# A change to a kernel

A Trainium2 kernel in raw Bass. Each change is traced through the code before it is run; then its result is given, and at the end why.

## The inputs

From the reference program:

~~~python
kernel_name = 'mk_gnn_preln_d4_gnn_r64_111ab1'
~~~

The reference program's inputs, by name, type and shape:

~~~text
x: float32 [100000, 64]
src: int32 [50000]
dst: int32 [50000]
edge_type_16: int32 [50000]
L0_gnn_weight: float32 [16, 64, 64]
L1_gnn_Wl: float32 [3, 64, 64]
L1_gnn_Wr: float32 [3, 64, 64]
L1_gnn_b: float32 [3, 64]
L2_gnn_weight1: float32 [64, 64]
L2_gnn_weight2: float32 [64, 64]
L3_gnn_Wl1: float32 [128, 64]
L3_gnn_bl1: float32 [128]
L3_gnn_Wr1: float32 [128, 64]
L3_gnn_br1: float32 [128]
L3_gnn_att1: float32 [4, 32]
L3_gnn_bias1: float32 [128]
L3_gnn_Wl2: float32 [64, 128]
L3_gnn_bl2: float32 [64]
L3_gnn_Wr2: float32 [64, 128]
L3_gnn_br2: float32 [64]
L3_gnn_att2: float32 [1, 64]
L3_gnn_bias2: float32 [64]
~~~

## The kernel

This version passes the check below. Parts that the changes do not touch are left out, as marked.

~~~python
from contextlib import ExitStack
import numpy as np
import concourse.bass as bass
from concourse import mybir
ALU = mybir.AluOpType
ACT = mybir.ActivationFunctionType
F32 = mybir.dt.float32
F16 = mybir.dt.float16
I32 = mybir.dt.int32
AX_X = mybir.AxisListType.X
P = 128
N = 100000
E = 50000
D = 64
D2 = 2 * D
C = 28
CHUNKS = 14
TURNS = CHUNKS // 2
TILES = C * CHUNKS
ROWS = P * TILES
G4 = 4
GROUPS = C // G4
PC = 14
PCHUNKS = TILES // PC
# ... lines 25 to 44 left out
 MISS, SCR, CNT_C) = range(18)
IX_FT, IX_FTG, IX_LASTQ, IX_LAST, IX_OUT, IX_FT4, IX_LAST4, NEG = range(8)
class Chain:
    def __init__(self, eng, sem):
        self.eng, self.sem, self.n = eng, sem, 0
    def reset(self):
        if self.n:
            self.eng.wait_ge(self.sem, 1)
        self.eng.sem_clear(self.sem)
        self.n = 0
# ... lines 55 to 58 left out
def build_program(nc, x, src, dst, etype, w0, wl, wr, wb, w1, w2, gwl1, gbl1, gwr1, gbr1, gatt1, gbias1,
                  gwl2, gbl2, gwr2, gbr2, gatt2, gbias2, out):
    with ExitStack() as ctx:
        def sb(name, shape, dt=F32):
            return ctx.enter_context(nc.sbuf_tensor(name, shape, dt))
        def dram(name, shape, dt=F32):
# ... lines 65 to 70 left out
        states = [dram(f"states{k}", [2 * ROWS, D]) for k in range(3)] + [dram("states3", [3 * ROWS, D])]
# ... lines 72 to 86 left out
        same, tail, rest = edges("same"), edges("tail"), edges("rest")
        first_seg, last_seg, first_tail = edges("first_seg"), edges("last_seg"), edges("first_tail")
        inv_in, rs_in, rs_src, rs_dst = edges("inv_in"), edges("rs_in"), edges("rs_src"), edges("rs_dst")
        etf = edges("etf")
        tmp = edges("tmp")
        srci, dsti = edges("srci", I32), edges("dsti", I32)
# ... lines 93 to 95 left out
        G = sb("G", [P, 2, C * D])
        XB = sb("XB", [P, 2, C * D])
        HH = sb("HH", [P, 2, C * D2])
        R = sb("R", [P, 2, C * D2])
# ... lines 100 to 106 left out
        st = sb("st", [P, 4, C])
# ... lines 108 to 137 left out
        def sem(name):
            return ctx.enter_context(nc.semaphore(name))
# ... lines 140 to 149 left out
        s_rscaled = sem("second_operands_scaled")
# ... lines 151 to 155 left out
        g_flat, x_flat = (t.rearrange("p b n -> p (b n)") for t in (G[:], XB[:]))
# ... lines 157 to 171 left out
        s_ld, s_st = [sem("loaded0"), sem("loaded1")], [sem("stored0"), sem("stored1")]
        s_res = [sem("residual_loaded0"), sem("residual_loaded1")]
        s_turned, s_copied = sem("groups_transposed"), sem("transposed_copied")
# ... lines 175 to 181 stand in the diff
        s_exp, s_elu = sem("exponentials_made"), sem("elu_made")
        s_sums, s_leaky, s_scored = sem("score_sums_copied"), sem("leaky_made"), sem("groups_scored")
        s_sm = sem("softmax_step")
        s_flags, s_scaled = sem("scan_flags_made"), sem("scaled_rows_made")
        HC = D2 // 2 * C
        FEATS = R[:, 0, :].rearrange("p (f t) -> p f t", t=C)
        FLAGS = [R[:, 1, k * HC:(k + 1) * HC].rearrange("p (f t) -> p f t", t=C) for k in range(2)]
# ... lines 189 to 193 left out
        s_left = sem("left_halves_copied")
# ... lines 195 to 208 left out
        CD = C * D
        ALL = GROUPS * CHUNKS
        def edge_units(v):
            made = [("step0", v), ("back2", v - 3)], [("step1", v - 1), ("sum", v - 1), ("back1", v - 2)], [("step2", v - 2), ("back0", v - 1)]
# ... lines 213 to 235 left out
        NW = NC * D
# ... lines 237 to 245 left out
        def node_units(v):
            made = [("turn", v), ("step0", v - 1), ("step1", v - 2), ("step2", v - 3), ("back", v - 4)]
            return [(stage, w) for stage, w in made if 0 <= w < NGROUPS]
# ... lines 249 to 253 left out
        NEAR = [G[:, 0, :], G[:, 1, :], HH[:, 0, CD:], HH[:, 1, CD:]]
# ... lines 255 to 257 left out
        BANKS = 8
# ... lines 259 to 265 left out
        counts, before = {}, {}
        def plan(phase, **adds):
            for name, n in adds.items():
                before[phase, name] = counts.get(name, 0)
                counts[name] = counts.get(name, 0) + n
        plan("prep", patch=16, carry=1, ln=1)
# ... lines 272 to 281 stand in the diff
        plan("sum2", ld=2 * TURNS * 16, st=TURNS * 16, scan=CHUNKS, ready=CHUNKS, carry=1, patch=32, patched=16)
        BAR = {name: n for n, name in enumerate(["setup", "bins", "edges", "prep"])}
        for name in LAYERS:
            BAR[name] = len(BAR)
            BAR[name + " patch"] = len(BAR)
        for name in ("att1", "soft1", "sum1", "sum1 patch", "att2", "soft2", "sum2", "sum2 patch"):
            BAR[name] = len(BAR)
        AHEAD = 2
        XL = [t.rearrange("p b n -> p (b n)") for t in (G[:], XB[:])]
        def chunk(t, c, width):
            return t[:, bass.ds(c * width, width)]
        def over(ap, n):
            return ap.unsqueeze(2).broadcast_to([ap.shape[0], ap.shape[1], n])
        def cut(ap, n=D):
            return ap.rearrange("p (m n) -> p m n", n=n)
# ... lines 297 to 311 left out
        def _(sp):
# ... lines 313 to 390 left out
            for name in s_kept:
                for b in range(2):
                    sp.wait_ge(s_kept[name][b], 16 * TURNS)
# ... lines 394 to 400 left out
            def layer_streams(phase, late, stores, finished, c_of=lambda i: i):
                def load_late(i, it, b):
                    for to, of in late(c_of(i), b):
                        sp.dma_start(to, of).then_inc(s_ld[b], 16)
                def store(i, it, b):
# ... lines 406 to 408 left out
                    sp.wait_ge(s_st[b], before[phase, "st"] + 16 * len(stores(0, 0)) * (it + 1))
# ... lines 410 to 417 left out
            def products_out(phase):
                def wait(i, b):
                    sp.wait_ge(s_out, before[phase, "group"] + AHEAD + GROUPS * (i + 1))
                return wait
            def chunk_done(phase):
                def wait(i, b):
                    sp.wait_ge(s_done, before[phase, "done"] + 1 + i)
# ... lines 425 to 427 left out
            def layer_program(k, layer):
                normed = k >= 2
                kept = 1 + normed
                def right_in(i, b):
                    sp.dma_start(cut(HH[:, b, :], D2)[:, :, D:], cut(chunk(table[k], i, CD))).then_inc(s_ld[b], 16)
# ... lines 433 to 438 left out
                def stored(b, turns):
                    sp.wait_ge(s_st[b], before[layer, "st"] + 16 * kept * turns)
                def body(i, b, last_it, first=False, more=True):
                    sp.wait_ge(s_scan, before[layer, "scan"] + 1 + i)
                    sp.dma_start(chunk(total[k + 1], i, CD), R[:, b, 0:CD]).then_inc(s_tot[b], 16)
                    if normed and not first:
                        sp.wait_ge(s_done, before[layer, "done"] + i)
                        states_out(i - 1, 1 - b)
                    if more:
                        sp.wait_ge(s_copied, before[layer, "group"] + GROUPS * (i + 1))
                        right_in(i + 2, b)
                    if not normed:
                        sp.wait_ge(s_out, before[layer, "group"] + AHEAD + GROUPS * (i + 1))
# ... lines 452 to 466 left out
                if normed:
                    sp.wait_ge(s_done, before[layer, "done"] + CHUNKS)
                    states_out(CHUNKS - 1, 1)
                for b in range(2):
                    sp.wait_ge(s_tot[b], before[layer, "tot"] + 16 * (TURNS + 1))
# ... lines 472 to 477 left out
            def att1_states(i, b):
                sp.dma_start(XB[:, b, :], chunk(table[4], i * (-1) + (CHUNKS - 1), CD)).then_inc(s_ld[b], 16)
            def att1_turn(i, it, b, more=True):
                if more:
                    sp.wait_ge(s_ready, before["att1", "ready"] + 1 + i)
# ... lines 483 to 488 left out
            for b in range(2):
                att1_turn(CHUNKS - 2 + b, None, b, more=False)
                sp.wait_ge(s_st[b], before["att1", "st"] + 16 * TURNS)
            barrier()
            barrier()
            def load_sums(i, b):
                sp.dma_start(XL[b], chunk(xl1, i, 2 * CD)).then_inc(s_ld[b], 16)
            def sums(i, it, b, more=True):
                if more:
                    sp.wait_ge(s_scan, before["sum1", "scan"] + 1 + i)
                    load_sums(i + 2, b)
                sp.wait_ge(s_ready, before["sum1", "ready"] + 1 + i)
                sp.dma_start(chunk(total_g1, i, 2 * CD), HH[:, b, :]).then_inc(s_st[b], 16)
# ... lines 502 to 507 left out
            for b in range(2):
                sums(CHUNKS - 2 + b, TURNS - 1, b, more=False)
                sp.wait_ge(s_rows[b], 32 * (TURNS + 1))
                sp.wait_ge(s_st[b], before["sum1", "st"] + 16 * TURNS)
# ... lines 512 to 523 left out
            def dst_rows(i, b):
                sp.dma_start(XB[:, b, :], chunk(table_r2, CHUNKS - 1 - i, CD)).then_inc(s_ld[b], 16)
# ... lines 526 to 529 left out
            for i in range(CHUNKS):
                for j in range(4):
                    node_slot(4 * i + j)
                sp.wait_ge(s_done, before["att2", "done"] + 1 + i)
# ... lines 534 to 542 left out
            def scattered(i, b):
                sp.wait_ge(s_ready, before["sum2", "ready"] + 1 + i)
# ... lines 545 to 552 left out
        def _(pool):
            step = Chain(pool, chp)
            pool.memset(dsti[:], PAD).then_inc(s_fill, 1)
            pool.memset(srci[:], PAD).then_inc(s_fill, 1)
# ... lines 557 to 569 left out
            def gather(to, table_, idx, bound, signal):
                return pool.indirect_dma_start(to, None, table_, bass.IndirectOffsetOnAxis(ap=idx, axis=0),
                                               bounds_check=bound, oob_is_err=False).then_inc(signal, 16)
# ... lines 573 to 589 left out
            with pool.If(disorder > 0):
# ... lines 591 to 595 left out
                with pool.Fori(0, BITS) as bit:
# ... lines 597 to 611 left out
                    with pool.Fori(0, TURNS) as it:
                        for b in range(2):
# ... lines 614 to 621 left out
                            pool.wait_ge(s_place[b], bit * (TURNS * 16 * C) + it * (16 * C) + 16 * C)
# ... lines 623 to 632 left out
            for turn in range(2 * PCHUNKS):
                b, idx = turn % 2, (srci, dsti)[turn // PCHUNKS]
                if turn >= 2:
                    pool.wait_ge(s_pst[b], 16 * (turn // 2))
                for j in range(PC):
                    at = turn % PCHUNKS * PC + j
                    gather(PG[:, b, j * D:(j + 1) * D], x, idx[:, at:at + 1], N - 1, s_pg[b])
# ... lines 640 to 645 left out
            for t in range(TILES):
                gather(INFO[:, t, :], node_info, srcq[:, t:t + 1], P * LOB * HI - 1, s_infog)
            pool.wait_ge(s_infog, 16 * TILES)
            gather(PG[:, 0, 0:2], node_info, colsi[:, IX_LASTQ:IX_LASTQ + 1], P * LOB * HI - 1, s_patch)
# ... lines 650 to 653 left out
            def gathers(phase, table_, idx, free):
                for i in range(CHUNKS):
                    b = i % 2
                    if i >= 2:
# ... lines 658 to 664 stand in the diff
            at_tail, to_tail, last_tail = colsi[:, IX_FTG:IX_FTG + 1], colsi[:, IX_FT:IX_FT + 1], colsi[:, IX_LAST:IX_LAST + 1]
            to_tail4, last_tail4 = colsi[:, IX_FT4:IX_FT4 + 1], colsi[:, IX_LAST4:IX_LAST4 + 1]
            after("prep")
            gather(XB[:, 0, 0:D], by_row(resid[0]), at_tail, ROWS - 1, s_first)
            pool.wait_ge(s_fnorm, 1)
            scatter(O[:, 0, 0:D], states[0], to_tail, ROWS - 1, s_fput)
            scatter(XB[:, 0, 0:D], by_row(resid[0]), to_tail, ROWS - 1, s_fput)
            pool.wait_ge(s_fput, 32)
            for k, layer in enumerate(LAYERS):
                normed = k >= 2
                after(layer)
                gathers(layer, states[k][0:2 * ROWS, :], srcq, lambda i, it, b: pool.wait_ge(s_scan, before[layer, "scan"] - 1 + i))
                after(layer + " patch")
                gather(R[:, 0, 0:D], by_row(total[k + 1]), at_tail, ROWS - 1, s_patch)
                gather(HH[:, 0, D:D2], states[k][0:2 * ROWS, :], at_tail, ROWS - 1, s_patch)
                if normed:
                    gather(XB[:, 0, 0:D], by_row(resid[k - 2]), at_tail, ROWS - 1, s_patch)
                    pool.wait_ge(s_done, before[layer, "done"] + CHUNKS + 1)
                else:
                    pool.wait_ge(s_out, before[layer, "group"] + AHEAD + GROUPS * CHUNKS + 1)
                if k < 3:
                    scatter(O[:, 0, 0:D], states[k + 1], to_tail, ROWS - 1, s_patched)
                else:
                    scatter(O[:, 0, 0:D], states[3], to_tail4, 3 * ROWS - 1, s_patched)
                if normed:
# ... lines 690 to 696 stand in the diff
            scatter(O[:, 0, 0:D], states_l2, to_tail, ROWS - 1, s_patched)
            scatter(O[:, 0, C * D:C * D + D], by_row(table_r2), to_tail, ROWS - 1, s_patched)
            after("att2")
            gather(VB[:], by_row(table_r2), last_tail, ROWS - 1, s_patch)
            for i in range(CHUNKS):
# ... lines 702 to 704 left out
                for j in range(C):
                    gather(NEAR[i % 4][:, j * D:(j + 1) * D], states_l2, dsti[:, at + j:at + j + 1], ROWS, s_near[i % 4])
            after("sum2")
            for i in range(CHUNKS):
                b = i % 2
                pool.wait_ge(s_ready, before["sum2", "ready"] + 1 + i)
                for j in range(C):
                    scatter(O[:, b, j * D:(j + 1) * D], out, dstq[:, i * C + j:i * C + j + 1], N - 1, s_sc[b])
            after("sum2 patch")
            gather(R[:, 0, 0:D], by_row(total_g2), at_tail, ROWS - 1, s_patch)
            gather(XB[:, 0, 0:D], by_row(resid[2]), at_tail, ROWS - 1, s_patch)
# ... lines 716 to 719 left out
        def _(dve):
# ... lines 721 to 723 left out
            def col(k):
                return cols[:, k:k + 1]
# ... lines 726 to 915 left out
            def norm(x_in, h_out, n, ln, parts=P):
# ... lines 917 to 920 left out
                tt(xc, cut(x_in), over(mean, D), ALU.subtract).then_inc(s_xc, 1)
                dve.wait_ge(s_sq, ln)
                dve.tensor_reduce(var, sq, AX_X, ALU.add).then_inc(s_var, 1)
                dve.wait_ge(s_std, ln)
                step(dve.reciprocal(inv, dev))
                return dve.scalar_tensor_tensor(out=cut(h_out), in0=xc, scalar=0.0, in1=over(inv, D), op0=ALU.max, op1=ALU.mult)
            def scans(out_, in_, flags, initial, width, n=C, backward=False):
                order = slice(None, None, -1) if backward else slice(None)
                for f in range(width) if isinstance(width, int) else width:
                    last = dve.tensor_tensor_scan(out=out_[:, order, f], data0=flags[:, order], data1=in_[:, order, f],
                                                  initial=initial[:, f:f + 1], op0=ALU.mult, op1=ALU.add)
                return last
            def wait_done(phase, i):
                dve.wait_ge(s_done, before[phase, "done"] + 1 + i)
# ... lines 935 to 950 left out
            def masks(u):
                dve.wait_ge(s_at, u + 1)
                for half in range(2):
                    if u:
                        dve.wait_ge(s_mhalf, 2 * u - 1 + half)
# ... lines 956 to 960 left out
            def sum_messages(i, fs):
# ... lines 962 to 967 left out
                if fs.stop == D:
                    step(last)
                    cast(LAST[b], R[:, b, 2 * CD - D:]).then_inc(s_escan, 1)
# ... lines 971 to 973 left out
            def add_x_of_dst(i):
                dve.wait_ge(s_xd, 16 * (i + 1))
                dve.wait_ge(s_escan, i + 1)
                tt(XD, XD, R[:, i % 2, CD:], ALU.add).then_inc(s_added, 1)
# ... lines 978 to 1036 left out
            step(cast(srci[:], EE[:, 3, :]))
# ... lines 1038 to 1047 left out
            norm(XB[:, 0, 0:D], O[:, 0, 0:D], 1, before["prep", "ln"] + 1).then_inc(s_fnorm, 1)
            dve.wait_ge(s_patch, 16)
            step(ts(cols[:, SCR:SCR + 1], PG[:, 0, 0:1], 1.0, 0.0, ALU.subtract, ALU.max))
            step(cast(coli(IX_LAST), cols[:, SCR:SCR + 1]))
            step(ts(cols[:, MISS:MISS + 1], cols[:, SCR:SCR + 1], float(2 * ROWS), None, ALU.add))
            cast(coli(IX_LAST4), cols[:, MISS:MISS + 1]).then_inc(s_last, 1)
            dve.wait_ge(s_prep, 2)
            step(dve.reciprocal(rs_src[:], rs_src[:]))
            step(ts(col(SCR), col(SCR), 1.0, -1.0, ALU.min, ALU.add))
            tt(col(SCR), col(SCR), bias1c[:], ALU.max).then_inc(s_prep, 1)
            dve.wait_ge(s_carry, before["prep", "carry"] + 1)
            step(cast(cut(XC[:]), PS[:, 3, 0:D].unsqueeze(1).broadcast_to([P, C, D])))
            dve.nop().then_inc(s_prep, 1)
            barrier()
# ... lines 1062 to 1077 stand in the diff
                step(tt(XB[:, b, :], XB[:, b, :], O[:, b, 0:CD], ALU.add))
                for j in range(C):
                    last = dve.bn_stats(RSTATS[:, j, :], XB[:, b, j * D:(j + 1) * D])
                step(last)
# ... lines 1082 to 1088 left out
                dve.wait_ge(s_done, before[layer, "done"] + i)
                step(dve.reciprocal(inv, dev))
                dve.scalar_tensor_tensor(out=shift, in0=total_, scalar=-0.5, in1=inv, op0=ALU.mult, op1=ALU.mult).then_inc(s_scales, 1)
            def new_first(layer):
                o, xb = O[:, 0, 0:D], XB[:, 0, 0:D]
                step(tt(xb, xb, o, ALU.add))
                norm(xb, o, 1, before[layer, "ln"] + 1).then_inc(s_done, 1)
            for b in range(2):
# ... lines 1097 to 1118 stand in the diff
                    new_states(k, layer, i, b)
                def source_hots(i):
                    for h in range(2):
                        step(cast(HOT_AT[h], EE[:, 8:10, bass.ds(i * (2 * HOT_COLS) + (k * 2 * HOT_BATCHES + h) * HOT_COLS, HOT_COLS)]))
# ... lines 1123 to 1127 left out
                if k == 2:
                    dve.wait_ge(s_counted, 4 * HOT_BATCHES + AHEAD + 1)
                    ts(SRC_P, PS[:, 0, 0:TILES], 1.0, None, ALU.max).then_inc(s_deg, 1)
                    dve.wait_ge(s_deg, 2)
                    step.reset()
                    step(dve.reciprocal(rs_dst[:], rs_dst[:]))
# ... lines 1134 to 1144 stand in the diff
                        turn(2 * it + 2, it + 1, 0, it)
                    turn(CHUNKS - 1, TURNS - 1, 1, TURNS - 1)
                    step.reset()
# ... lines 1148 to 1163 stand in the diff
                barrier()
            def softmax(heads, X, Y, Z, at):
                pen_f, pen_b, pen = O[:, 0, 0:TILES], O[:, 0, TILES:2 * TILES], O[:, 0, 2 * TILES:3 * TILES]
                step(ts(pen_f, same[:], BIG, -BIG, ALU.mult, ALU.add))
# ... lines 1168 to 1174 left out
                row = lambda k: rowz[0:heads, k, :]
                step(cast(rowz[0:heads, 4:6, :].rearrange("h k p -> h (k p)"), PS[0:heads, 0, 0:2 * P]))
                step(dve.tensor_tensor_scan(out=row(6), data0=row(0), data1=row(4), initial=-BIG, op0=ALU.add, op1=ALU.max))
                step(dve.tensor_tensor_scan(out=row(7)[:, ::-1], data0=row(1)[:, ::-1], data1=row(5)[:, ::-1], initial=-BIG, op0=ALU.add, op1=ALU.max))
                step(dve.memset(rowz[0:heads, 4:6, :], -BIG))
                step(tt(row(4)[:, 1:], row(6)[:, 0:P - 1], row(2)[:, 1:], ALU.add))
                tt(row(5)[:, 0:P - 1], row(7)[:, 1:], row(3)[:, 0:P - 1], ALU.add).then_inc(s_sm, 1)
# ... lines 1182 to 1203 left out
            dve.wait_ge(s_patch, before["att1", "patch"] + 16)
            step(cast(HH[:, 1, D:D2], VB[:]))
            def spread(phase, i, it, b, to, initial):
                dve.wait_ge(s_ld[b], before[phase, "ld"] + 16 * (it + 1))
# ... lines 1208 to 1211 left out
            def operands1(i, it, b):
                step.reset()
                spread("att1", i, it, b, halves(b, C)[1], HH[:, 1 - b, D:D2]).then_inc(s_ready, 1)
                dve.wait_ge(s_ready, before["att1", "ready"] + 1 + i)
                step(dve.memset(col(SCR), 0.0))
            def scores1(i, it, b):
                dve.wait_ge(s_st[b], before["att1", "st"] + 16 * it)
# ... lines 1219 to 1243 left out
            def weighted(i, b, between=None):
                step.reset()
                dve.wait_ge(s_ld[b], before["sum1", "ld"] + 16 * (i // 2 + 1))
# ... lines 1247 to 1258 left out
                for h in range(2):
                    last = dve.tensor_tensor_scan(out=R[:, 0, h * HC:(h + 1) * HC], data0=FLAGS[i % 2].rearrange("p f t -> p (f t)"),
                                                  data1=PARTS[h].rearrange("p f t -> p (f t)"), initial=0.0, op0=ALU.mult, op1=ALU.add)
                    if h:
                        last.then_inc(s_scan, 1)
                    if between:
                        between(range(2, 4) if h == 0 else range(4, 6))
                if i >= 2:
                    dve.wait_ge(s_st[b], before["sum1", "st"] + 16 * (i // 2))
                dve.wait_ge(s_scan, before["sum1", "scan"] + 1 + i)
                for h in range(2):
                    last = tt(halves_of(HH[:, b, :], h), turned_of(FEATS[:, h * D:(h + 1) * D, :]), per_head(Ec, h), ALU.mult)
                last.then_inc(s_ready, 1)
                if between:
                    between(range(6, 7))
            def elu(i, b, g, n=G4):
# ... lines 1275 to 1278 left out
                dve.wait_ge(s_mult, before["sum1", "group"] + GROUPS * i + g + 1)
                dve.scalar_tensor_tensor(out=AT[:, k, 0:n * P], in0=PS[:, 4 + k, 0:n * P], scalar=bias1c[:], in1=SX[:, k, 0:n * P],
                                         op0=ALU.add, op1=ALU.max).then_inc(s_elu, 1)
            def elus(i, b):
                def some(groups):
# ... lines 1284 to 1297 left out
            dve.wait_ge(s_patch, before["sum1", "patch"] + 16)
            dve.wait_ge(s_carry, before["sum1", "carry"] + 1)
            step(tt(cut(R[:, 0, 0:D2], D2 // HEADS), cut(PS[:, 3, 0:D2], D2 // HEADS), over(tz[:, 5, :], D2 // HEADS), ALU.mult))
            tt(HH[:, 0, 0:D2], HH[:, 0, 0:D2], R[:, 0, 0:D2], ALU.add).then_inc(s_ready, 1)
            elu(CHUNKS, 0, 0, 1)
            barrier()
            dve.wait_ge(s_patch, before["att2", "patch"] + 16)
# ... lines 1305 to 1339 left out
            def scores2(i, b):
# ... lines 1341 to 1343 left out
                dve.wait_ge(s_ld[b], before["att2", "ld"] + 16 * (i // 2 + 1))
# ... lines 1345 to 1361 left out
                dve.tensor_reduce(Eb[:, 0, at], cut(two), AX_X, ALU.add).then_inc(s_done, 1)
# ... lines 1363 to 1373 left out
            def weighted2(i, it, b):
                step.reset()
                dve.wait_ge(s_ld[b], before["sum2", "ld"] + 32 * (it + 1))
                at = bass.ds(i * C, C)
                step(tt(cut(G[:, b, :]), cut(G[:, b, :]), over(Eb[:, 0, at], D), ALU.mult))
                scans(cut(R[:, b, 0:CD]), cut(G[:, b, :]), same[:, at], R[:, 1 - b, CD - D:CD], D).then_inc(s_scan, 1)
                dve.wait_ge(s_scan, before["sum2", "scan"] + 1 + i)
                result(R[:, b, 0:CD], O[:, b, 0:CD], XB[:, b, :], C, over(Ec[:, 0, at], D)).then_inc(s_ready, 1)
# ... lines 1382 to 1384 left out
            dve.wait_ge(s_patch, before["sum2", "patch"] + 32)
            dve.wait_ge(s_carry, before["sum2", "carry"] + 1)
            step(tt(R[:, 0, 0:D], R[:, 0, 0:D], PS[:, 3, 0:D], ALU.add))
            result(R[:, 0, 0:D], O[:, 0, 0:D], XB[:, 0, 0:D], 1, over(tz[:, 5, 0:1], D)).then_inc(s_sm, 1)
            barrier()
        @block.tensor
        def _(pe):
# ... lines 1392 to 1403 left out
            pe.matmul(PS[:, 3, 0:1], CARRY[:], inv_in[:, TILES - 1:TILES], start=True, stop=True).then_inc(s_trans, 1)
# ... lines 1405 to 1442 left out
            def messages(u, half):
                pe.wait_ge(s_mask, 2 * u + half + 1)
# ... lines 1445 to 1492 left out
            pe.matmul(PS[:, 5, 0:D], CARRY[:], LAST[1], start=True, stop=True).then_inc(s_ecarry, 1)
            barrier()
            pe.wait_ge(s_prep, 3)
# ... lines 1496 to 1502 stand in the diff
                for q in range(n):
                    last = pe.transpose(PS[:, 4 + k, q * P:(q + 1) * P], HH[:, b, (g * G4 + q) * D2:(g * G4 + q + 1) * D2], ident[:])
                last.then_inc(s_turned, 1)
            def multiply(phase, i, b, g, weights, bias, width, n=G4, to_bank=None, ready=None):
                k = (g + b * GROUPS) % 2
                at = before[phase, "group"] + GROUPS * i + g
                if ready is None:
                    pe.wait_ge(s_copied, before[phase, "group"] + GROUPS * i + g + 1)
                else:
                    pe.wait_ge(*ready(i, g))
                pe.wait_ge(s_out, at + 1)
                if bias is not None:
                    pe.matmul(cut(PS[:, 6 + k, 0:n * width], width), ones[:], bias.unsqueeze(1).broadcast_to([1, n, width]), start=True, stop=False, skip_group_check=True)
# ... lines 1516 to 1518 left out
                if width == D2:
                    last = pe.matmul(cut(PS[:, 6 + k, 0:n * D2], D2)[:, :, D:], ones[:], BG2[:, D:].unsqueeze(1).broadcast_to([1, n, D]), start=False,
                                     stop=True, skip_group_check=True)
                last.then_inc(s_mult, 1)
            def products(phase, *how, **more):
                def body(i, it, b):
                    for g in range(GROUPS + 2):
                        if g < GROUPS:
                            turn(phase, i, b, g, freed=more.get("ready"))
                        if g >= 2:
                            multiply(phase, i, b, g - 2, *how, **more)
                return body
            def carry(phase, width, at):
                pe.matmul(PS[:, 3, 0:width], CARRY[:], R[:, 1, at - width:at], start=True, stop=True).then_inc(s_carry, 1)
            for k, layer in enumerate(LAYERS):
# ... lines 1534 to 1545 stand in the diff
                if k == 1:
                    pe.matmul(PS[:, 0, 0:TILES], zeroh[:, 0:P], iota_h[:, 0:TILES], start=False, stop=True, skip_group_check=True).then_inc(s_counted, 1)
                barrier()
                carry(layer, D, C * D)
# ... lines 1550 to 1552 left out
            def sums1(i, b, g):
                k = (g + b * GROUPS) % 2
                at = before["att1", "group"] + GROUPS * i + g
# ... lines 1556 to 1558 left out
                for q in range(G4):
# ... lines 1560 to 1562 left out
            def scored1(i, b, g):
                k = (g + b * GROUPS) % 2
                pe.wait_ge(s_leaky, GROUPS * i + g + 1)
                for q in range(G4):
                    at = (g * G4 + q) * HEADS
                    last = pe.matmul(PS[:, 2 + b, at:at + HEADS], SX[:, k, q * P:(q + 1) * P], ATTD[:], start=True, stop=True,
# ... lines 1569 to 1575 stand in the diff
                    if 2 <= g < GROUPS + 2:
                        sums1(i, b, g - 2)
                    if g >= 3:
                        scored1(i, b, g - 3)
            paired(pe, TURNS, scores1)
# ... lines 1581 to 1594 left out
            def node_unit(stage, w):
                n, k = NODE_AT[stage, w], w % 2
                bank, half = n % BANKS, (w % 2) * NW // 2
                if n >= BANKS:
                    pe.wait_ge(s_nput, n + 1 - BANKS)
                if stage == "turn":
                    pe.wait_ge(s_nh, w + 1)
                    for q in range(4):
                        last = pe.transpose(PS[:, bank, q * NP_:(q + 1) * NP_], HN[w // 2 % 2][:, half + q * P:half + (q + 1) * P],
# ... lines 1604 to 1615 left out
            ready = lambda i, g: (s_elu, GROUPS * i + g + 1 + AHEAD)
# ... lines 1617 to 1632 left out
        def _(act):
            barrier = Barrier(act)
            act.wait_ge(s_keys, 3)
            act.activation(rs_in[:], inv_in[:], ACT.Sqrt).then_inc(s_trans, 1)
            barrier()
            barrier()
            def square(n, ln, parts=P):
                act.wait_ge(s_xc, ln)
                act.activation(SQ[0:parts, 0:n * D], XC[0:parts, 0:n * D], ACT.Square).then_inc(s_sq, 1)
            def root(n, ln, parts=P):
                act.wait_ge(s_var, ln)
                act.activation(st[0:parts, 2, 0:n], st[0:parts, 1, 0:n], ACT.Sqrt, bias=epsc[0:parts, :], scale=1.0 / D).then_inc(s_std, 1)
# ... lines 1645 to 1648 left out
            def turned(u):
# ... lines 1650 to 1653 left out
                act.copy(AT[:, u % 2, :], PS[:, u % 2, :]).then_inc(s_at, 1)
            def message_out(u):
# ... lines 1656 to 1658 left out
                act.copy(MSG[u % 2], PS[:, 4, 0:256]).then_inc(s_mcopy, 1)
            def put(stage, u):
# ... lines 1661 to 1674 left out
                act.copy(to[:, g * 256:(g + 1) * 256], of).then_inc(s_put, 1)
# ... lines 1676 to 1725 left out
            act.activation(cols[:, SCR:SCR + 1], bias1c[:], ACT.Exp).then_inc(s_prep, 1)
            barrier()
            def copy(phase, i, b, g, n=G4):
                k = (g + b * GROUPS) % 2
                at = before[phase, "group"] + GROUPS * i + g
                act.wait_ge(s_turned, at + 1)
                act.wait_ge(s_mult, at + 1)
                act.copy(AT[:, k, 0:n * P], PS[:, 4 + k, 0:n * P]).then_inc(s_copied, 1)
            def multiplied(phase, i, g):
                act.wait_ge(s_mult, before[phase, "group"] + GROUPS * i + g + 1 + AHEAD)
# ... lines 1736 to 1743 left out
            def products(phase, first, put, beside=None):
                def body(i, it, b):
                    for g in range(GROUPS + 2):
                        if g < GROUPS:
                            first(phase, i, b, g)
                        if g >= 2:
                            put(phase, i, b, g - 2)
                        if beside:
                            beside(i, g)
                return body
            for k, layer in enumerate(LAYERS):
                normed = k >= 2
                def free(i, b):
                    act.wait_ge(s_st[b], before[layer, "st"] + ((i - b) * (8 * (1 + normed)) if not isinstance(i, int) else
                                                                (i - b) // 2 * 16 * (1 + normed)))
                def scaled(i, groups):
                    b = i % 2
                    for g in groups:
                        if g == 0:
                            act.wait_ge(s_ld[b], before[layer, "ld"] + 16 * (i // 2 + 1))
                        for j in range(g * G4, (g + 1) * G4):
                            right = HH[:, b, j * D2 + D:(j + 1) * D2]
                            last = act.activation(right, right, ACT.Copy, scale=rs_dst[:, i * C + j:i * C + j + 1])
                        if g == GROUPS - 1:
                            last.then_inc(s_rscaled, 1)
# ... lines 1769 to 1786 left out
                if k == 3:
                    scaled(0, range(GROUPS))
                    for i in range(CHUNKS):
# ... lines 1790 to 1794 left out
                        products(layer, copy, put, beside)(i, i // 2, i % 2)
                    for g in range(GROUPS + 2):
                        normed_before(CHUNKS, 1, g)
                elif k == 2:
                    for i in range(CHUNKS):
                        products(layer, copy, put, (lambda i, g: normed_before(i, (i - 1) % 2, g)) if i else None)(i, i // 2, i % 2)
                    for g in range(GROUPS + 2):
                        normed_before(CHUNKS, 1, g)
                else:
                    paired(act, TURNS, products(layer, copy, put))
                barrier()
                copy(layer, CHUNKS, 0, 0, 1)
                put(layer, CHUNKS, 0, 0, 1, free=None)
                if normed:
                    norm(1, before[layer, "ln"] + 1)
                barrier()
            def score_sums(phase, i, b, g):
                k = (g + b * GROUPS) % 2
                multiplied(phase, i, g)
# ... lines 1814 to 1824 stand in the diff
                act.wait_ge(s_sm, at + 5)
                act.activation(X[:, 0:heads, :], X[:, 0:heads, :], ACT.Exp).then_inc(s_sm, 1)
            softmax(Ea, HEADS, 0)
            barrier()
            def exponential(phase, i, b, g, n=G4):
                k = (g + b * GROUPS) % 2
                act.wait_ge(s_turned, before[phase, "group"] + GROUPS * i + g + 1)
                act.wait_ge(s_elu, GROUPS * i + g + 1)
                act.activation(SX[:, k, 0:n * P], PS[:, 4 + k, 0:n * P], ACT.Exp, bias=bias1c[:]).then_inc(s_exp, 1)
            def second_operands(phase, i, b, g, n=G4, it=None):
# ... lines 1835 to 1838 left out
                rows_ = cut(PS[:, 6 + k, 0:n * D2], D2)
                act.copy(cut(O[:, b, g * 256:g * 256 + n * D]), rows_[:, :, 0:D])
                act.copy(cut(O[:, b, C * D + g * 256:C * D + g * 256 + n * D]), rows_[:, :, D:]).then_inc(s_out, 1)
            for b in range(2):
                act.sem_inc(s_rows[b], 32)
            def flags(i):
                act.wait_ge(s_flags, i + 1)
                if i >= 2:
                    act.wait_ge(s_scan, before["sum1", "scan"] + i - 1)
                act.copy(FLAGS[i % 2][:, :, 1:], same[:, i * C + 1:(i + 1) * C].unsqueeze(1).broadcast_to([P, D, C - 1])).then_inc(s_flags, 1)
# ... lines 1849 to 1864 left out
            def node_put(stage, w):
                n, k = NODE_AT[stage, w], w % 2
                bank, half = n % BANKS, (w % 2) * NW // 2
# ... lines 1868 to 1890 left out
            def rest_flags(i):
# ... lines 1892 to 1895 left out
                act.copy(REST[i % 2][:, :, 0:C - 1], rest[:, at:at + C - 1].unsqueeze(1).broadcast_to([P, D, C - 1])).then_inc(s_rest, 1)
# ... lines 1897 to 1934 left out
~~~

## The check

Each version is built for the chip and then run in the instruction-level simulator with its race detector on. The run must end, and the outputs must be finite and agree with the reference within bounds. A version can fail by a data race, a semaphore race, a deadlock, NaN or inf, wrong values, a read of memory that it has not written, or a refusal by the build. The simulator fills memory that was never written with NaN and refuses most reads of bytes that still belong to an earlier tile. The race detector takes semaphore waits and drains, with what follows from them, as order. Queue order serves between TensorE's matmuls and transposes, except in the row-tile case below; on another engine it does not order a compute instruction's write after an earlier compute instruction's read, whatever the distance. It also counts as data races, when nothing orders them, two engines on one PSUM bank and 32-partition quadrant, reads included; two matmuls from different row tiles of one tiling mode into one bank and quadrant; and two Pool instructions in which different Q7 cores both read or both write the same 16 partitions, the cores being counted from each operand's start partition. A wait on an engine's compute instruction covers its earlier compute instructions. Most reads of SBUF or PSUM bytes last written under another tensor's name are refused, padding included.

## Change 1, to the kernel above

~~~diff
--- before.py
+++ after.py
@@ -175,7 +175,7 @@
         s_mult, s_out = sem("groups_multiplied"), sem("products_copied")
         s_ready, s_done = sem("chunk_ready"), sem("chunk_done")
         s_carry = sem("carry_multiplied")
-        s_g = [sem("gathered0"), sem("gathered1")]
+        s_g = [[sem(f"gathered{b}_group{g}") for g in range(GROUPS)] for b in range(2)]
         s_scan = sem("chunk_scanned")
         s_patch, s_patched = sem("patch_rows_gathered"), sem("patch_rows_scattered")
         s_prep, s_lone = sem("prep_step"), sem("lone_xl2_stored")
@@ -272,10 +272,10 @@
         LAYERS = [f"layer{k}" for k in range(4)]
         for k, layer in enumerate(LAYERS):
             normed = k >= 2
-            plan(layer, ld=TURNS * 16, res=normed * TURNS * 16, st=(1 + normed) * TURNS * 16, tot=TURNS * 16, gath=TURNS * 16 * C,
-                 scan=CHUNKS, ready=CHUNKS + 1, group=GROUPS * CHUNKS + 1, done=(CHUNKS + 1) * normed, ln=normed, carry=1,
+            plan(layer, ld=TURNS * 16, res=normed * TURNS * 16, st=(1 + normed) * TURNS * 16, tot=TURNS * 16, gath=TURNS * 16 * G4,
+                 scan=CHUNKS, ready=GROUPS * CHUNKS + 1, group=GROUPS * CHUNKS + 1, done=(CHUNKS + 1) * normed, ln=normed, carry=1,
                  patch=(2 + normed) * 16, patched=(1 + normed) * 16)
-        plan("att1", ld=TURNS * 16, st=TURNS * 16, gath=TURNS * 16 * C, ready=CHUNKS, group=GROUPS * CHUNKS, patch=16)
+        plan("att1", ld=TURNS * 16, st=TURNS * 16, gath=TURNS * 16 * G4, ready=CHUNKS, group=GROUPS * CHUNKS, patch=16)
         plan("sum1", ld=TURNS * 16, st=TURNS * 16, scan=CHUNKS, ready=CHUNKS + 1, group=GROUPS * CHUNKS + 1, carry=1,
              patch=16, patched=32)
         plan("att2", ld=TURNS * 16, done=CHUNKS, patch=16)
@@ -658,7 +658,7 @@
                         free(i, i // 2, b)
                     at = (i if phase in LAYERS else CHUNKS - 1 - i) * C
                     for j in range(C):
-                        gather(G[:, b, j * D:(j + 1) * D], table_, idx[:, at + j:at + j + 1], table_.shape[0] - 1, s_g[b])
+                        gather(G[:, b, j * D:(j + 1) * D], table_, idx[:, at + j:at + j + 1], table_.shape[0] - 1, s_g[b][j // G4])
             def scatter(of, table_, idx, bound, signal):
                 return pool.indirect_dma_start(table_, bass.IndirectOffsetOnAxis(ap=idx, axis=0), of, None,
                                                bounds_check=bound, oob_is_err=False).then_inc(signal, 16)
@@ -690,7 +690,7 @@
                     scatter(XB[:, 0, 0:D], by_row(resid[k - 1]), to_tail, ROWS - 1, s_patched)
             after("att1")
             gather(VB[:], states[3], last_tail4, 3 * ROWS - 1, s_patch)
-            gathers("att1", states[3], srci, lambda i, it, b: pool.wait_ge(s_left, i - 1))
+            gathers("att1", states[3], srci, lambda i, it, b: pool.wait_ge(s_left, GROUPS * (i - 1)))
             after("sum1 patch")
             gather(HH[:, 0, 0:D2], by_row(total_g1, D2), at_tail, ROWS - 1, s_patch)
             pool.wait_ge(s_out, before["sum1", "group"] + AHEAD + GROUPS * CHUNKS + 1)
@@ -1062,16 +1062,20 @@
             def halves(b, n):
                 both = cut(HH[:, b, 0:n * D2], D2)
                 return both[:, :, 0:D], both[:, :, D:]
-            def per_row(array, i, first, n):
-                return over(array[:, bass.ds(i * C, C)] if n == C else col(first), D)
-            def operands(k, i, b, n):
-                r, (left, right) = cut(R[:, b, 0:n * D]), halves(b, n)
+            def operands(k, i, b, g):
+                some = slice(g * G4, (g + 1) * G4)
+                r, (left, right) = cut(R[:, b, 0:CD])[:, some], (half[:, some] for half in halves(b, C))
+                factor = over((inv_in if k < 3 else rs_in)[:, bass.ds(i * C + g * G4, G4)], D)
                 if k < 3:
-                    return tt(left, r, per_row(inv_in, i, INV_FT, n), ALU.mult)
-                step(tt(left, r, per_row(rs_in, i, RSIN_FT, n), ALU.mult))
-                if n == 1:
-                    step(tt(right, right, over(col(RSDST_FT), D), ALU.mult))
+                    return tt(left, r, factor, ALU.mult)
+                step(tt(left, r, factor, ALU.mult))
                 return tt(right, right, left, ALU.mult)
+            def first_operands(k):
+                r, (left, right) = R[:, 0, 0:D], (half[:, 0] for half in halves(0, 1))
+                if k < 3:
+                    return ts(left, r, col(INV_FT), None, ALU.mult)
+                step(ts(left, r, col(RSIN_FT), None, ALU.mult))
+                return dve.scalar_tensor_tensor(out=right, in0=right, scalar=col(RSDST_FT), in1=left, op0=ALU.mult, op1=ALU.mult)
             def new_states(k, layer, i, b):
                 total_, spread_, dev, inv, shift, diff = RLN
                 at = RNORMS + (k - 2) * CHUNKS + i
@@ -1097,22 +1101,31 @@
                 dve.sem_inc(s_tot[b], 16)
             for k, layer in enumerate(LAYERS):
                 normed = k >= 2
-                def gathered(i, it, b):
+                def rows_of(i, it, b):
                     step.reset()
                     dve.wait_ge(s_tot[b], before[layer, "tot"] + 16 * (it + 1))
                     step(dve.memset(col(SCR), 0.0))
-                    dve.wait_ge(s_g[b], before[layer, "gath"] + 16 * C * (it + 1))
-                    if k == 3:
-                        step(tt(cut(G[:, b, :]), cut(G[:, b, :]), over(rs_src[:, bass.ds(i * C, C)], D), ALU.mult))
-                    scans(cut(R[:, b, 0:CD]), cut(G[:, b, :]), same[:, bass.ds(i * C, C)], R[:, 1 - b, CD - D:CD], D).then_inc(s_scan, 1)
-                def state(i, it, b):
-                    dve.wait_ge(s_scan, before[layer, "scan"] + 1 + i)
-                    step(dve.memset(col(SCR), 0.0))
-                    if k == 3:
-                        dve.wait_ge(s_rscaled, i + 1)
-                    else:
-                        dve.wait_ge(s_ld[b], before[layer, "ld"] + 16 * (it + 1))
-                    operands(k, i, b, C).then_inc(s_ready, 1)
+                    for g in range(GROUPS):
+                        dve.wait_ge(s_g[b][g], before[layer, "gath"] + 16 * G4 * (it + 1))
+                        if k == 3:
+                            some = cut(G[:, b, g * G4 * D:(g + 1) * G4 * D])
+                            step(tt(some, some, over(rs_src[:, bass.ds(i * C + g * G4, G4)], D), ALU.mult))
+                        for j in range(g * G4, (g + 1) * G4):
+                            row_before = R[:, b, (j - 1) * D:j * D] if j else R[:, 1 - b, CD - D:CD]
+                            row = dve.scalar_tensor_tensor(out=R[:, b, j * D:(j + 1) * D], in0=row_before, scalar=same[:, bass.ds(i * C + j, 1)],
+                                                           in1=G[:, b, j * D:(j + 1) * D], op0=ALU.mult, op1=ALU.add)
+                            if j < C - 1:
+                                step(row)
+                        if g == GROUPS - 1:
+                            row.then_inc(s_scan, 1)
+                            dve.wait_ge(s_scan, before[layer, "scan"] + 1 + i)
+                        if g == 0:
+                            if k == 3:
+                                dve.wait_ge(s_rscaled, i + 1)
+                            else:
+                                dve.wait_ge(s_ld[b], before[layer, "ld"] + 16 * (it + 1))
+                            step(dve.memset(col(SCR), 0.0))
+                        operands(k, i, b, g).then_inc(s_ready, 1)
                 def finish(i, it, b):
                     dve.wait_ge(s_res[b], before[layer, "res"] + 16 * (it + 1))
                     dve.wait_ge(s_out, before[layer, "group"] + AHEAD + GROUPS * (i + 1))
@@ -1134,11 +1147,9 @@
                     step(tt(tmp[:], rs_dst[:], first_tail[:], ALU.mult))
                     step(dve.tensor_reduce(col(RSDST_FT), tmp[:], AX_X, ALU.add))
                 if normed:
-                    gathered(0, 0, 0)
-                    state(0, 0, 0)
+                    rows_of(0, 0, 0)
                     def turn(i, it, b, last_it):
-                        gathered(i, it, b)
-                        state(i, it, b)
+                        rows_of(i, it, b)
                         finish(i - 1, last_it, 1 - b)
                     with dve.Fori(0, TURNS - 1) as it:
                         turn(2 * it + 1, it, 1, it)
@@ -1148,16 +1159,16 @@
                     finish(CHUNKS - 1, TURNS - 1, 1)
                 else:
                     def turn(i, it, b):
-                        gathered(i, it, b)
-                        state(i, it, b)
+                        step.reset()
                         source_hots(i)
+                        rows_of(i, it, b)
                     paired(dve, TURNS, turn)
                 step.reset()
                 barrier()
                 dve.wait_ge(s_patch, before[layer, "patch"] + 16 * (2 + normed))
                 dve.wait_ge(s_carry, before[layer, "carry"] + 1)
                 step(tt(R[:, 0, 0:D], R[:, 0, 0:D], PS[:, 3, 0:D], ALU.add))
-                operands(k, CHUNKS, 0, 1).then_inc(s_ready, 1)
+                first_operands(k).then_inc(s_ready, 1)
                 if normed:
                     dve.wait_ge(s_out, before[layer, "group"] + AHEAD + GROUPS * CHUNKS + 1)
                     new_first(layer)
@@ -1496,7 +1507,12 @@
             pe.matmul(PS[:, 3, 0:D], cols[:, SCR:SCR + 1].broadcast_to([P, P]), WG2[:, 0:D], start=True, stop=True).then_inc(s_carry, 1)
             barrier()
             def turn(phase, i, b, g, n=G4, freed=None):
-                pe.wait_ge(s_ready, before[phase, "ready"] + 1 + i)
+                if phase in LAYERS:
+                    pe.wait_ge(s_ready, before[phase, "ready"] + GROUPS * i + g + 1)
+                else:
+                    pe.wait_ge(s_ready, before[phase, "ready"] + 1 + i)
+                if phase == "att1":
+                    pe.wait_ge(s_left, GROUPS * i + g + 1)
                 if 2 <= g < GROUPS:
                     pe.wait_ge(*(freed(i, g - 2) if freed else (s_copied, before[phase, "group"] + GROUPS * i + g - 1)))
                 k = (g + b * GROUPS) % 2
@@ -1534,12 +1550,12 @@
                 how = (WD[:, k, :], BS[:, k, :], D) if k < 3 else (W12[:], None, D)
                 made = products(layer, *how)
                 def counted(i, it, b):
-                    made(i, it, b)
                     for h in range(2):
                         pe.wait_ge(s_hot2, i * 2 + (k * 2 * HOT_BATCHES + h + 1))
                         for j in range(HOT_COLS):
                             last = pe.matmul(PS[:, 0, 0:TILES], HOT_P[h][:, j, :], HOT_T[h][:, j, :], start=False, stop=False, skip_group_check=True)
                         last.then_inc(s_counted, 1)
+                    made(i, it, b)
                 if k == 0:
                     pe.matmul(PS[:, 0, 0:TILES], zeroh[:, 0:P], iota_h[:, 0:TILES], start=True, stop=False, skip_group_check=True).then_inc(s_counted, AHEAD)
                 paired(pe, TURNS, counted if k < 2 else made)
@@ -1569,7 +1585,6 @@
                                      skip_group_check=True)
                 last.then_inc(s_scored, 1)
             def scores1(i, it, b):
-                pe.wait_ge(s_left, 1 + i)
                 for g in range(GROUPS + 3):
                     if g < GROUPS:
                         turn("att1", i, b, g)
@@ -1814,11 +1829,17 @@
                 if isinstance(g, int) and g >= 2:
                     act.wait_ge(s_scored, GROUPS * i + g - 1)
                 act.activation(SX[:, k, 0:512], PS[:, k, :], ACT.Identity, bias=blc[:, 0:1]).then_inc(s_sums, 1)
-            put_scores = products("att1", copy, score_sums)
             def scores1(i, it, b):
-                act.wait_ge(s_g[b], before["att1", "gath"] + 16 * C * (it + 1))
-                act.copy(cut(HH[:, b, :], D2)[:, :, 0:D], cut(G[:, b, :])).then_inc(s_left, 1)
-                put_scores(i, it, b)
+                def left(g):
+                    act.wait_ge(s_g[b][g], before["att1", "gath"] + 16 * G4 * (it + 1))
+                    some = slice(g * G4, (g + 1) * G4)
+                    act.copy(cut(HH[:, b, :], D2)[:, some, 0:D], cut(G[:, b, :])[:, some]).then_inc(s_left, 1)
+                def first(phase, i, b, g):
+                    if g + 1 < GROUPS:
+                        left(g + 1)
+                    copy(phase, i, b, g)
+                left(0)
+                products("att1", first, score_sums)(i, it, b)
             paired(act, TURNS, scores1)
             barrier()
             def softmax(X, heads, at):
~~~

### Trace

1. Hunks in order.
- `s_g`: two semaphores become 2×7, one per buffer and group.
- `plan`: `gath` goes from 16·28 to 16·4 per turn; layer `ready` goes from 15 to 99.
- Pool `gathers`: each gather increments `s_g[b][j // G4]`.
- Pool att1 `free`: waits `s_left` at 7(i-1).
- `operands` becomes per group; `first_operands` serves the patch row (HH, R, column scalars).
- `rows_of` replaces `gathered` and `state`; the scans become 28 `scalar_tensor_tensor` row steps.
- `turn`: `source_hots` now precedes the rows.
- PE `turn`: per-group `s_ready`, per-group `s_left` in att1.
- PE `counted`: counting matmuls (bank 0) come before `made`.
- PE `scores1` loses its chunk-wide `s_left` wait.
- ACT `scores1`: seven left copies per chunk, one group ahead.

2. Gather counts. C = 28, G4 = 4, GROUPS = 7, so `j // G4` runs 0 to 6, four gathers each. Each semaphore gains 64 per chunk of its parity. Turn it = 0 waits for 64, it = 3 for 256, it = 6 for 448, and a layer adds 7·64 = 448 = `TURNS * 16 * G4`. Layer 1 begins at 448, att1 at 1792. Can a later chunk's gather fill an earlier count? Chunk i+2 is issued only after `before[layer, "scan"] - 1 + (i+2)`, that is scan i+1, which follows all seven group waits of chunk i. Each full count is unambiguous.

3. Overwriting G. `s_scan` is on row 27 only. The earlier rows, and layer 3's in-place scaling, sit ahead of it on DVE, and a wait on an instruction covers its earlier ones. Pool's reuse of `G[:, b]` therefore follows every read.

4. Row arithmetic. The scan gave out = same·previous + G, with `R[:, 1 - b, CD - D:CD]` as initial. The new row is `(row_before * same) + G`: at j = 0 the same initial, at j = 13 `R[:, b, 12*D:13*D]`, at j = 27 row 26. Values match, and chunk 0 reads the bytes the scan read. Each row but the last is passed to `step`; the last increments `s_scan` and is waited on before group 6's operands. Does the next chunk's first row see row 27? That wait has already been met. Chain's call is left out; the use made of it throughout is an increment and a wait.

5. Legality of the row instruction. in0 and in1 are [P, 64] in SBUF, starting at partition 0. The scalar is a [P, 1] fp32 slice, a legal pointer scalar by the Trainium skill's VectorE page. In the loops `bass.ds(i * C + j, 1)` makes its offset register-held. The printed code has no other DVE pointer scalar of that kind, and the Trainium skill does not say whether such a scalar may be. This stays a modest build risk.

6. R reused. Before chunk i+2 writes `R[:, b]`, `s_tot[b]` covers the DMA read of chunk i. DVE's own reads of group 6 in chunk i end with `s_ready`, not `step`; the following `step(dve.memset(col(SCR), 0.0))` completes after them, so the write is ordered. Reads by groups 0 to 5 are followed by stepped rows.

7. HH left. Group 0 waits on `s_ld[b]` (or `s_rscaled`, which rests on it) before `operands`. `right_in(i + 2)` is issued after `s_copied` has all seven groups of chunk i, so the transposes have finished reading HH. In layer 3, left is stepped before `tt(right, right, left)`. PE group g waits for 7i+g+1: chunk 0 takes 1 to 7, chunk 6 takes 43 to 49, chunk 13 takes 92 to 98. The patch turn takes 99, supplied by `first_operands`. Total 99 equals the plan.

8. Does `s_scan` now depending on the right-half load close a cycle? ld(i) is issued by SP in body(i-2), after scan(i-2), copied(i-2) and, when normed, done through finish(i-3). DVE runs finish(i-3) after rows_of(i-2), ahead of rows_of(i). Without norms, body(i-1) needs out(i-2) first, but ld(i) was already issued. In layer 3 `scaled(i)` must run in ACT before or beside products(i-1); the exact `beside` is left out, but DVE needed that count before finish(i-1) in the old order too. No cycle appears.

9. `first_operands`. `half[:, 0]` is [P, 64]; `ts(left, r, col(INV_FT), None, ALU.mult)` has the same argument form as other `ts` calls. In layer 3, (right·RSDST)·left equals the earlier product. Left is stepped first. Shapes agree.

10. `source_hots` moved. `step.reset()` is followed by its steps, then by `rows_of`'s reset, which waits for at least 1 before the clear. PE `counted(i)` needs only hots(i), which no longer waits for rows(i); hots(i+1) can wait only on counts that PE makes before `made(i)` or `made(i+1)`. So no deadlock, and the totals of `s_hot2` and `s_counted` stand. In the loops of layers 0 and 1 bank 0 is still touched only by these matmuls, `made` using banks 4 to 7.

11. One order is lost: hots(0) used to follow the wait on `s_g`, which Pool reached only after `pool.wait_ge(s_fput, 32)`. If `HOT_P` or `HOT_T` lies over XB or O, layer 0's first write could meet Pool's scatter reading `XB[:, 0, 0:D]`. Where the HOT buffers lie, and whether the barrier includes that completion, is left out. This remains an open possibility, not a finding.

12. att1. ACT `left(0)`, then `left(g + 1)` before `copy(g)`; g = 6 adds none, so 7 per chunk and 98 in all. PE waits for 7i+g+1: 1 first, 98 last. Pool at i = 2 waits for 7, at i = 13 for 84, exactly all groups of chunk i-2. The copies overwrite HH left of chunk i-2; ACT's `s_turned` waits over chunks i-2 and i-1 came first. `left(g + 1)` waits only on gathers, which rest on older left copies, so ACT and PE do not wait in a ring. The right half keeps its `s_ready` wait, at 1+i in att1.

13. The remainder. Twelve more semaphores are added; not all names are printed. No buffer grows.

14. Weighing. Counts, values and reuse of R, G and HH hold on the printed lines. The riskiest new access is the row chain reading the row just written, closed by `step(row)` and, across chunks, by the wait on `s_scan`. Open points are the HOT buffers' placement, hence a race at layer 0, and the register-held scalar. The forecast is a pass, with a race as the leading alternative.

Verdict before the run: it passes the check (chance of passing: 70 in 100).

### Result

The version passed the check. It also gave the right result on a Trainium2 chip.

## Why change 1 passed

A near version deadlocked:

~~~text
DeadlockException: Deadlock detected!
simulate(): machine quiescent with 19 timeline(s) still parked — deadlock:
  Core 0: DVE waits for an instruction of its own.
  The program has branches, so an instruction said to be still to come may never run.
  Core 0: DVE is stuck at I-43970 (FusedRegOps, just before kernel.py:1138): dve_step (Sem101) is 30 and must be >= 37. DVE I-18102 (TensorCopy, kernel.py:1135) adds 1 on each pass of its loop, and DVE is stuck in that loop at I-43970; 1004 more instructions would add to it.
  Core 0: ACT is stuck at I-38280 (EventSemaphore, just before kernel.py:1747): groups_transposed (Sem157) is 14 and must be >= 15. PE 
~~~

From that version to this one:

~~~diff
--- before.py
+++ after.py
@@ -1160,4 +1160,5 @@
                 else:
                     def turn(i, it, b):
+                        step.reset()
                         source_hots(i)
                         rows_of(i, it, b)
~~~

The easiest place to break is `turn` for the layers without normalisation. `paired(dve, TURNS, turn)` is a loop whose body is built once, while `Chain` keeps `self.n` in Python: each wait value is baked in, whereas the semaphore carries over from the previous pass. A body must therefore bring both to zero before its first step, or else leave the semaphore at its end where it stood at loop entry. The old `turn` did so, because `gathered` opened with `step.reset()` and `source_hots` came later. Now `source_hots(i)` runs first and its own `step(cast(...))` precedes the reset inside `rows_of`, so the added `step.reset()` is what keeps it right.

The near version lacks only that line. Its message fits a recount: after the reset, `rows_of` steps one memset, 27 rows and one memset, 29 in all for k < 3. The next pass's cast, the TensorCopy I-18102, makes 30, yet the wait asks for 37. So the count at loop entry was likely 36, left by steps before the loop. ACT's `groups_transposed` at 14, with 15 needed, shows two chunks of 7 groups done: the stop is in chunk 2, the second pass. PE and ACT then starve. The rule comes from the code of `Chain` and the message.

The trace in hindsight. The forecast was right. Its numbers recount: 448 and 1792, 99, 84, 98, twelve semaphores. Step 10 came closest to deciding, noting that "`step.reset()` is followed by its steps", but never asked what the count would be on a second pass without that line. Steps 8, 10 and 11 leaned on left-out lines. The run settles step 5's doubt, since the register-held pointer scalar built and ran right on the chip, and step 11's, since the detector reported no race over the HOT buffers; where those lie remains unprinted.

To carry over. When a stepped instruction is moved ahead of a counter's reset inside a loop built once, compare the baked wait at loop entry with the semaphore's value at the end of the body, and check that a reset comes before the first step.
